# A change to a kernel

A Trainium2 kernel in Tile for eight cores. Each change is traced through the code before it is run; then its result is given, and at the end why.

## The inputs

From the reference program:

~~~python
kernel_name = 'mk_adaln_d1_jaxref_r8_c6b569'
~~~

The reference program's inputs, by name, type and shape, before any split over the cores:

~~~text
L0_attn_x: bfloat16 [16, 256, 256]
L0_attn_Wq: bfloat16 [256, 256]
L0_attn_bq: bfloat16 [256]
L0_attn_Wk: bfloat16 [256, 256]
L0_attn_bk: bfloat16 [256]
L0_attn_Wv: bfloat16 [256, 256]
L0_attn_bv: bfloat16 [256]
L0_attn_Wo: bfloat16 [256, 256]
L0_attn_bo: bfloat16 [256]
L0_attn_spiral_weight: bfloat16 [16]
L0_attn_helix_rotation: bfloat16 [256]
L0_ffn_gate_w: bfloat16 [256, 32]
L0_ffn_wg: bfloat16 [32, 256, 96]
L0_ffn_wu: bfloat16 [32, 256, 96]
L0_ffn_wd: bfloat16 [32, 96, 256]
L0_ffn_sg: bfloat16 [256, 192]
L0_ffn_su: bfloat16 [256, 192]
L0_ffn_sd: bfloat16 [192, 256]
L0_c: bfloat16 [16, 256]
L0_wmod: bfloat16 [256, 1536]
~~~

## The kernel

This version passes the check below.

~~~python
import numpy as np
import concourse.bass as bass
import concourse.tile as tile
from concourse import mybir
from concourse.kernels.custom_comms.mesh import tile_mesh_allgather_device
F32 = mybir.dt.float32
F16 = mybir.dt.float16
BF = mybir.dt.bfloat16
AF = mybir.ActivationFunctionType
ALU = mybir.AluOpType
AX = mybir.AxisListType
ET = mybir.EngineType
NB = 24
def input_shard_spec():
    return {
        "L0_attn_x": (("core_a", "core_b", "hbm"), None, None),
        "L0_c": (("core_a", "core_b", "hbm"), None),
    }
def _const16():
    ident = np.eye(128, dtype=np.float16)
    sel = np.zeros((128, 2, 128), np.float16)
    for e in range(2):
        for i in range(4):
            sel[32 * i + e, e, :] = 1
    ones = np.ones((128, 128), np.float16)
    return np.concatenate([ident, sel.reshape(128, 256), ones], axis=1)
def _const32():
    m = np.zeros((128, 2), np.float32)
    p = np.arange(128)
    for e in range(2):
        m[:, e] = ((p // 16) % 2 == e)
    return m
def kernel(tc, ins, outs):
    nc = tc.nc
    out = outs[0]
    g = {k.replace("L0_attn_", "").replace("L0_ffn_", "").replace("L0_", ""): v for k, v in ins.items()}
    c16_d = nc.inline_tensor(_const16(), name="c16")
    c32_d = nc.inline_tensor(_const32(), name="c32")
    with (
        tc.sbuf_pool(name="sb", bufs=1) as P,
        tc.sbuf_pool(name="wk", bufs=2) as W,
        tc.psum_pool(name="ps", bufs=1) as PS,
        tc.manual_schedule(engines={ET.PE, ET.Activation, ET.DVE, ET.Pool, ET.SP}),
    ):
        xs = P.tile([128, 4, 256], BF, name="xs")
        cT = P.tile([128, 2, 2], BF, name="cT")
        wmod = P.tile([128, 2, 1536], BF, name="wmod")
        c16 = P.tile([128, 512], F16, name="c16")
        c32 = P.tile([128, 2], F32, name="c32")
        vec = P.tile([128, 6, 2], BF, name="vec")
        wnat = P.tile([128, 4, 2, 256], BF, name="wnat")
        wg = P.tile([128, 2, 32, 96], BF, name="wg")
        wu = P.tile([128, 2, 32, 96], BF, name="wu")
        wd = P.tile([128, 24, 256], BF, name="wd")
        gw = P.tile([128, 2, 32], BF, name="gw")
        sg = P.tile([128, 2, 192], BF, name="sg")
        su = P.tile([128, 2, 192], BF, name="su")
        sd = P.tile([96, 2, 256], BF, name="sd")
        x2d = g["x"].rearrange("b s d -> (b s) d").rearrange("(k p) d -> p k d", p=128)
        wm = g["wmod"].rearrange("(p j) n -> p j n", j=2)
        def wload(eng, n, k):
            eng.dma_start(out=wnat[:, n], in_=g[k].rearrange("(j p) d -> p j d", p=128))
        def vload(n, k):
            nc.gpsimd.dma_start(out=vec[:, n], in_=g[k].rearrange("(j p) -> p j", p=128))
        nc.sync.dma_start(out=xs[:, 0:2], in_=x2d[:, 0:2])
        nc.scalar.dma_start(out=cT[:], in_=g["c"].rearrange("b (p j) -> p b j", j=2))
        nc.gpsimd.dma_start(out=c16[:], in_=c16_d[:])
        nc.scalar.dma_start(out=wmod[:, :, 0:512], in_=wm[:, :, 0:512])
        wload(nc.sync, 0, "Wq")
        wload(nc.sync, 1, "Wk")
        vload(0, "helix_rotation")
        sp = g["spiral_weight"]
        for j in range(2):
            nc.gpsimd.dma_start(
                out=vec[:, 5, j:j + 1],
                in_=sp[8 * j:8 * j + 8].unsqueeze(1).to_broadcast([8, 16]),
            )
        vload(1, "bq")
        vload(2, "bk")
        nc.gpsimd.dma_start(out=c32[:], in_=c32_d[:])
        wload(nc.sync, 2, "Wv")
        nc.sync.dma_start(out=xs[:, 2:4], in_=x2d[:, 2:4])
        nc.sync.dma_start(out=wmod[:, :, 512:1536], in_=wm[:, :, 512:1536])
        wload(nc.sync, 3, "Wo")
        for j in range(2):
            nc.sync.dma_start(out=wg[:, j], in_=g["wg"][:, 128 * j:128 * j + 128].rearrange("e p f -> p e f"))
            nc.sync.dma_start(out=wu[:, j], in_=g["wu"][:, 128 * j:128 * j + 128].rearrange("e p f -> p e f"))
        nc.sync.dma_start(out=gw[:], in_=g["gate_w"].rearrange("(j p) n -> p j n", p=128))
        nc.sync.dma_start(out=sg[:], in_=g["sg"].rearrange("(j p) n -> p j n", p=128))
        nc.sync.dma_start(out=su[:], in_=g["su"].rearrange("(j p) n -> p j n", p=128))
        nc.sync.dma_start(out=sd[:], in_=g["sd"].rearrange("(p j) n -> p j n", j=2))
        nc.sync.dma_start(out=wd[:], in_=g["wd"].rearrange("e f d -> (e f) d").rearrange("(p c) d -> p c d", c=24))
        ident = c16[:, 0:128]
        sel = c16[:, 128:384].rearrange("p (e k) -> p e k", e=2)
        ones = c16[:, 384:512]
        nhalf = P.tile([128, 2], F32, name="nhalf")
        warm = P.tile([128, 2], F32, name="warm")
        csF = P.tile([128, 2, 2], F32, name="csF")
        csT = P.tile([128, 2, 2, 2], F16, name="csT")
        y = P.tile([128, 2], F32, name="y")
        yr = P.tile([128, 2], F32, name="yr")
        f = P.tile([128, 2], F32, name="f")
        fE = P.tile([128, 2, 2], F32, name="fE")
        fb = P.tile([128, 2, 2], F32, name="fb")
        b32 = P.tile([128, 4, 2], F32, name="b32")
        mod = P.tile([128, 6, 2, 2], F32, name="mod")
        mlo = P.tile([128, 6, 2, 2], F32, name="mlo")
        WT = P.tile([128, 3, 2, 256], BF, name="WT")
        gaWo = P.tile([128, 2, 2, 256], F16, name="gaWo")
        dgb = P.tile([128, 2, 3, 2, 128], F16, name="dgb")
        gbb = P.tile([128, 2, 256], F32, name="gbb")
        gabo = P.tile([128, 2, 2], F32, name="gabo")
        hT = P.tile([128, 2, 512], F16, name="hT")
        qT = P.tile([128, 2, 2, 2, 256], F16, name="qT")
        kT = P.tile([128, 2, 2, 256], F16, name="kT")
        Va = P.tile([128, 4, 16, 17], F16, name="Va")
        mn = P.tile([128, 2, 2, 2, 128], BF, name="mn")
        aT = P.tile([128, 2, 2, 256], F16, name="aT")
        x2 = P.tile([128, 4, 256], F32, name="x2")
        h2T = P.tile([128, 2, 512], F16, name="h2T")
        C = P.tile([128, 512], BF, name="C")
        ao = P.tile([128, 2, 2, 2, 8, 16], F16, name="ao")
        acB = P.tile([128, 26, 256], BF, name="acB")
        yb = P.tile([128, 4, 256], BF, name="yb")
        allb = P.tile([128, 2, 8, 512], BF, name="allb")
        def ring(shape=(128, 2, 256), dt=F32, nm="r"):
            return PS.tile(list(shape), dt, name=nm, tag="r", bufs=6)
        def misc(shape, dt, nm):
            return PS.tile(list(shape), dt, name=nm, tag="m", bufs=1)
        nc.vector.memset(warm[:], 0.0)
        nc.gpsimd.memset(nhalf[:], -0.5)
        nc.vector.memset(mn[:], 0.0)
        nc.vector.memset(Va[:, :, :, 16:17], 1.0)
        nc.scalar.activation(warm[:], warm[:], AF.Silu)
        def ln1(b, eng):
            mv = W.tile([128, 2, 2], F32, name="mv1")
            for q in range(2):
                st = W.tile([128, 6], F32, name="st1")
                nc.vector.bn_stats(st[:], xs[:, 2 * b + q])
                nc.vector.bn_aggr(mv[:, q], st[:])
            ve = W.tile([128, 2], F32, name="ve1")
            rs = W.tile([128, 2], F32, name="rs1")
            nc.vector.tensor_scalar(ve[:], mv[:, :, 1], 1e-5, None, ALU.add)
            nc.gpsimd.tensor_tensor(rs[:], ve[:], nhalf[:], ALU.pow)
            return mv, rs
        def ln1_norm(b, mv, rs, eng):
            xh = W.tile([128, 2, 256], F16, name="xh")
            for q in range(2):
                eng.tensor_scalar(xh[:, q], xs[:, 2 * b + q], mv[:, q, 0:1], rs[:, q:q + 1], ALU.subtract, ALU.mult)
            return xh
        def ln1_T(b, xh):
            hp = ring((128, 2, 256), F16, "hp")
            for q in range(2):
                for j in range(2):
                    nc.tensor.transpose(hp[:, j, 128 * q:128 * q + 128], xh[:, q, 128 * j:128 * j + 128], ident)
            for j in range(2):
                nc.scalar.activation(hT[:, j, 256 * b:256 * b + 256], hp[:, j], AF.Identity, bias=mod[:, 0, j, b:b + 1], scale=mod[:, 1, j, b:b + 1])
        def wT(n):
            wp = ring(nm="wp")
            for jd in range(2):
                for jo in range(2):
                    nc.tensor.matmul(wp[:, jd, 128 * jo:128 * jo + 128], lhsT=wnat[:, n, jo, 128 * jd:128 * jd + 128], rhs=ident, start=True, stop=True)
            nc.scalar.copy(WT[:, n], wp[:])
        def proj_q(b, T, dve):
            hb = hT[:, :, 256 * b:256 * b + 256]
            qp = ring((128, 256), F32, "qp")
            for j in range(2):
                nc.tensor.matmul(qp[:], lhsT=WT[:, 0, j, 128 * T:128 * T + 128], rhs=hb[:, j], start=(j == 0), stop=(j == 1))
            nc.scalar.activation(qT[:, b, T, 0], qp[:], AF.Identity, bias=fb[:, 0, T:T + 1], scale=fE[:, 0, T:T + 1])
            if dve:
                nc.vector.tensor_scalar(qT[:, b, T, 1], qp[:], fE[:, 1, T:T + 1], fb[:, 1, T:T + 1], ALU.mult, ALU.add)
            else:
                nc.scalar.activation(qT[:, b, T, 1], qp[:], AF.Identity, bias=fb[:, 1, T:T + 1], scale=fE[:, 1, T:T + 1])
        def proj_k(b, T, dve):
            hb = hT[:, :, 256 * b:256 * b + 256]
            kp = ring((128, 256), F32, "kp")
            for j in range(2):
                nc.tensor.matmul(kp[:], lhsT=WT[:, 1, j, 128 * T:128 * T + 128], rhs=hb[:, j], start=(j == 0), stop=(j == 1))
            if dve:
                nc.vector.tensor_scalar(kT[:, b, T], kp[:], b32[:, 1, T:T + 1], None, ALU.add)
            else:
                nc.scalar.activation(kT[:, b, T], kp[:], AF.Identity, bias=b32[:, 1, T:T + 1])
        def proj_v(b):
            vp = ring(nm="vp")
            for k in range(2):
                for j in range(2):
                    nc.tensor.matmul(vp[:, k], lhsT=hT[:, j, 256 * b + 128 * k:256 * b + 128 * k + 128], rhs=WT[:, 2, j], start=(j == 0), stop=(j == 1))
            nc.scalar.copy(Va[:, 2 * b:2 * b + 2, :, 0:16], vp[:].rearrange("p k (h d) -> p k h d", h=16))
        def S(b, T, q):
            s = [ring(nm="s") for _ in range(4)]
            for e in range(2):
                for i in range(4):
                    nc.tensor.matmul(s[i][:, e], lhsT=qT[32 * i:32 * i + 32, b, T, e, 128 * q:128 * q + 128], rhs=kT[32 * i:32 * i + 32, b, T], start=True, stop=True)
            mq = mn[:, b, T, q].rearrange("p (i r) -> p i r", r=32)
            for i in range(4):
                nc.vector.tensor_reduce(mq[:, i, 0:2], s[i][:], axis=AX.X, op=ALU.max, negate=True)
        def M(b, T):
            mtp = misc([128, 256], F32, "mtp")
            for q in range(2):
                nc.tensor.matmul(mtp[:, 128 * q:128 * q + 128], lhsT=mn[:, b, T, q], rhs=ident, start=True, stop=True)
            mT = W.tile([128, 256], BF, name="mT")
            nc.scalar.copy(mT[:], mtp[:])
            pT = W.tile([128, 2, 4, 2, 256], F16, name="pT")
            return mT, pT
        def St(b, T, kb, mp):
            mT, pT = mp
            t = [ring(nm="t") for _ in range(4)]
            for e in range(2):
                for i in range(4):
                    nc.tensor.matmul(t[i][:, e], lhsT=kT[32 * i:32 * i + 32, b, T, 128 * kb:128 * kb + 128], rhs=qT[32 * i:32 * i + 32, b, T, e], start=True, stop=False)
                for i in range(4):
                    nc.tensor.matmul(t[i][:, e], lhsT=sel[32 * i:32 * i + 32, e], rhs=mT[32 * i:32 * i + 32], start=False, stop=True)
            for i in range(4):
                nc.scalar.activation(pT[:, kb, i], t[i][:], AF.Exp)
        def AV(b, T, mp):
            pT = mp[1]
            av = PS.tile([128, 2, 8, 17], F32, name="av", tag="av", bufs=1)
            for q in range(2):
                for i in range(4):
                    for e in range(2):
                        for kb in range(2):
                            nc.tensor.matmul(av[:, q, 2 * i + e], lhsT=pT[:, kb, i, e, 128 * q:128 * q + 128], rhs=Va[:, 2 * b + kb, 8 * T + 2 * i + e], start=(kb == 0), stop=(kb == 1))
            return av
        def norm(b, T, av):
            rec = W.tile([128, 2, 8], F32, name="rec")
            nc.vector.reciprocal(rec[:], av[:, :, :, 16])
            nc.vector.tensor_tensor(ao[:, b, T], av[:, :, :, 0:16], rec[:].unsqueeze(3).to_broadcast([128, 2, 8, 16]), ALU.mult)
        def aoT(b, T):
            ap = misc([128, 256], F16, "ap")
            for q in range(2):
                nc.tensor.transpose(ap[:, 128 * q:128 * q + 128], ao[:, b, T, q].rearrange("p h d -> p (h d)"), ident)
            nc.scalar.activation(aT[:, b, T], ap[:], AF.Identity, bias=b32[:, 2, T:T + 1])
        def outproj(b):
            xp = misc([128, 2, 256], F32, "xp")
            for q in range(2):
                nc.tensor.matmul(xp[:, q], lhsT=ident, rhs=xs[:, 2 * b + q], start=True, stop=False, skip_group_check=True)
                for jb in range(2):
                    nc.tensor.matmul(xp[:, q, 128 * jb:128 * jb + 128], lhsT=ones, rhs=dgb[:, b, 1, jb], start=False, stop=False, skip_group_check=True)
                for j in range(2):
                    nc.tensor.matmul(xp[:, q], lhsT=aT[:, b, j, 128 * q:128 * q + 128], rhs=gaWo[:, b, j], start=False, stop=(j == 1), skip_group_check=True)
            return xp
        def ln2(b, xp):
            mv = W.tile([128, 2, 2], F32, name="mv2")
            for q in range(2):
                st = W.tile([128, 6], F32, name="st2")
                nc.vector.bn_stats(st[:], xp[:, q])
                nc.vector.bn_aggr(mv[:, q], st[:])
            ve = W.tile([128, 2], F32, name="ve2")
            rs = W.tile([128, 2], F32, name="rs2")
            nc.vector.tensor_scalar(ve[:], mv[:, :, 1], 1e-5, None, ALU.add)
            nc.gpsimd.tensor_tensor(rs[:], ve[:], nhalf[:], ALU.pow)
            nc.scalar.copy(x2[:, 2 * b:2 * b + 2], xp[:])
            return mv, rs
        def ln2_norm(b, xp, mv, rs):
            xh = W.tile([128, 2, 256], F16, name="xh2")
            for q in range(2):
                nc.vector.tensor_scalar(xh[:, q], xp[:, q], mv[:, q, 0:1], rs[:, q:q + 1], ALU.subtract, ALU.mult)
            return xh
        def h2(b, xh):
            hp = misc([128, 2, 256], F16, "hp2")
            for q in range(2):
                for j in range(2):
                    nc.tensor.transpose(hp[:, j, 128 * q:128 * q + 128], xh[:, q, 128 * j:128 * j + 128], ident)
            for j in range(2):
                nc.scalar.activation(h2T[:, j, 256 * b:256 * b + 256], hp[:, j], AF.Identity, bias=mod[:, 3, j, b:b + 1], scale=mod[:, 4, j, b:b + 1])
        def logits(b):
            lp = misc([128, 2, 32], F32, "lp")
            for q in range(2):
                for j in range(2):
                    nc.tensor.matmul(lp[:, q], lhsT=h2T[:, j, 256 * b + 128 * q:256 * b + 128 * q + 128], rhs=gw[:, j], start=(j == 0), stop=(j == 1))
            sc = W.tile([128, 2, 32], F32, name="sc")
            nc.scalar.activation(sc[:], lp[:], AF.Exp, scale=-1.0)
            return sc
        def route(b, sc):
            nc.vector.tensor_scalar(sc[:], sc[:], 1.0, None, ALU.add)
            nc.vector.reciprocal(sc[:], sc[:])
            top = W.tile([128, 2, 8], F32, name="top")
            wt = W.tile([128, 2, 32], F32, name="wt")
            den = W.tile([128, 2], F32, name="den")
            wx = W.tile([128, 2, 32, 4], F16, name="wx")
            for q in range(2):
                nc.vector.max(top[:, q], sc[:, q])
            for q in range(2):
                nc.vector.scalar_tensor_tensor(wt[:, q], sc[:, q], top[:, q, 5:6], sc[:, q], ALU.is_ge, ALU.mult, accum_out=den[:, q:q + 1])
            nc.vector.tensor_scalar(den[:], den[:], 1e-20, None, ALU.add)
            nc.vector.reciprocal(den[:], den[:])
            for q in range(2):
                nc.vector.tensor_scalar(wx[:, q], wt[:, q].unsqueeze(2).to_broadcast([128, 32, 4]), den[:, q:q + 1], None, ALU.mult)
            return wx
        def ctr(b, wx):
            cp = misc([128, 256], F16, "cp")
            for q in range(2):
                nc.tensor.transpose(cp[:, 128 * q:128 * q + 128], wx[:, q].rearrange("p e r -> p (e r)"), ident)
            nc.vector.tensor_copy(C[:, 256 * b:256 * b + 256], cp[:])
        def gated(m):
            sgn = W.tile([128, 2, 2], F32, name="sgn")
            nc.vector.tensor_scalar(sgn[:], mod[:, m], 0.0, 2.0, ALU.is_ge, ALU.mult)
            nc.vector.scalar_tensor_tensor(mod[:, m], mod[:, m], -1.0, mod[:, m], ALU.mult, ALU.max)
            nc.vector.tensor_scalar(mod[:, m], mod[:, m], 0.25, None, ALU.max)
            nc.vector.scalar_tensor_tensor(mod[:, m], sgn[:], -1.0, mod[:, m], ALU.add, ALU.mult)
        def modcols(m0, m1):
            mp = ring((128, 6, 2, 4), F32, "mp")
            for m in range(m0, m1):
                for jb in range(2):
                    for j in range(2):
                        cols = wmod[:, j, 256 * m + 128 * jb:256 * m + 128 * jb + 128]
                        nc.tensor.matmul(mp[:, m, jb], lhsT=cols, rhs=csT[:, j].rearrange("p h b -> p (h b)"), start=(j == 0), stop=(j == 1))
            nc.vector.tensor_copy(mlo[:, m0:m1], mp[:, m0:m1, :, 2:4])
            nc.vector.tensor_tensor(mod[:, m0:m1], mp[:, m0:m1, :, 0:2], mlo[:, m0:m1], ALU.add)
        def diag(b, n, col):
            for jb in range(2):
                nc.gpsimd.tensor_scalar(dgb[:, b, n, jb], ident, col[:, jb, b:b + 1], None, ALU.mult)
        def gawo(b):
            wp = ring(nm="wp")
            for jd in range(2):
                for jo in range(2):
                    nc.tensor.matmul(wp[:, jd, 128 * jo:128 * jo + 128], lhsT=wnat[:, 3, jo, 128 * jd:128 * jd + 128], rhs=dgb[:, b, 0, jo], start=True, stop=True)
            nc.scalar.copy(gaWo[:, b], wp[:])
        mvA, rsA = ln1(0, nc.vector)
        nc.scalar.activation(csF[:], cT[:].rearrange("p b j -> p j b"), AF.Silu)
        nc.vector.tensor_copy(csT[:, :, 0], csF[:])
        nc.vector.tensor_tensor(csT[:, :, 1], csF[:], csT[:, :, 0], ALU.subtract)
        xhA = ln1_norm(0, mvA, rsA, nc.vector)
        MAGIC = 1.5 * 2.0 ** 23
        nc.vector.tensor_scalar(y[:], vec[:, 0], 1.0 / np.pi, None, ALU.mult)
        nc.vector.tensor_scalar(yr[:], y[:], MAGIC, -MAGIC, ALU.add, ALU.add)
        nc.vector.tensor_tensor(y[:], y[:], yr[:], ALU.subtract)
        nc.vector.tensor_scalar(y[:], y[:], 0.4999999, -0.4999999, ALU.min, ALU.max)
        wT(0)
        modcols(0, 2)
        nc.vector.tensor_scalar(mod[:, 1], mod[:, 1], 1.0, None, ALU.add)
        nc.scalar.activation(f[:], y[:], AF.Sin, scale=float(2 * np.pi))
        wT(1)
        ln1_T(0, xhA)
        nc.vector.scalar_tensor_tensor(f[:], f[:], 0.125, vec[:, 5], ALU.mult, ALU.mult)
        nc.vector.tensor_copy(b32[:, 0:2], vec[:, 1:3])
        for e in range(2):
            nc.vector.tensor_scalar(fE[:, e], f[:], c32[:, e:e + 1], None, ALU.mult)
            nc.vector.tensor_tensor(fb[:, e], fE[:, e], b32[:, 0], ALU.mult)
        proj_q(0, 0, True)
        proj_k(0, 0, True)
        proj_q(0, 1, False)
        proj_k(0, 1, False)
        vload(3, "bv")
        vload(4, "bo")
        S(0, 0, 0)
        mvB, rsB = ln1(1, nc.vector)
        S(0, 0, 1)
        wT(2)
        xhB = ln1_norm(1, mvB, rsB, nc.gpsimd)
        m0 = M(0, 0)
        St(0, 0, 0, m0)
        S(0, 1, 0)
        proj_v(0)
        St(0, 0, 1, m0)
        S(0, 1, 1)
        modcols(2, 6)
        gated(2)
        gated(5)
        nc.vector.tensor_scalar(mod[:, 4], mod[:, 4], 1.0, None, ALU.add)
        nc.vector.tensor_copy(b32[:, 2:4], vec[:, 3:5])
        for b in range(2):
            nc.vector.tensor_tensor(gabo[:, :, b], mod[:, 2, :, b], b32[:, 3], ALU.mult)
        diag(0, 0, mod[:, 2])
        diag(0, 1, gabo[:])
        diag(1, 0, mod[:, 2])
        diag(1, 1, gabo[:])
        diag(0, 2, mod[:, 5])
        diag(1, 2, mod[:, 5])
        ln1_T(1, xhB)
        for T in range(2):
            proj_q(1, T, False)
            proj_k(1, T, False)
        a0 = AV(0, 0, m0)
        m1 = M(0, 1)
        norm(0, 0, a0)
        St(0, 1, 0, m1)
        S(1, 0, 0)
        proj_v(1)
        aoT(0, 0)
        St(0, 1, 1, m1)
        S(1, 0, 1)
        a1 = AV(0, 1, m1)
        m2 = M(1, 0)
        norm(0, 1, a1)
        gawo(0)
        St(1, 0, 0, m2)
        S(1, 1, 0)
        aoT(0, 1)
        xpA = outproj(0)
        lA = ln2(0, xpA)
        St(1, 0, 1, m2)
        S(1, 1, 1)
        xh2A = ln2_norm(0, xpA, *lA)
        a2 = AV(1, 0, m2)
        norm(1, 0, a2)
        h2(0, xh2A)
        m3 = M(1, 1)
        St(1, 1, 0, m3)
        scA = logits(0)
        wxA = route(0, scA)
        aoT(1, 0)
        St(1, 1, 1, m3)
        gawo(1)
        ctr(0, wxA)
        a3 = AV(1, 1, m3)
        norm(1, 1, a3)
        gp = ring(nm="gp")
        for b in range(2):
            for jb in range(2):
                nc.tensor.matmul(gp[:, b, 128 * jb:128 * jb + 128], lhsT=ones, rhs=dgb[:, b, 2, jb], start=True, stop=True)
        nc.scalar.copy(gbb[:], gp[:])
        def block(b, n, fast=False):
            M_ = 96 if n < 2 else 128
            gu = ring(nm="gu")
            for z, src, sh in ((0, wg, sg), (1, wu, su)):
                for j in range(2):
                    if n < 2:
                        lw = sh[:, j, n:192:2]
                    else:
                        lw = src[:, j].rearrange("p e f -> p (e f)")[:, n - 2:3072:24]
                    nc.tensor.matmul(gu[0:M_, z], lhsT=lw, rhs=h2T[:, j, 256 * b:256 * b + 256], start=(j == 0), stop=(j == 1))
            si = W.tile([128, 256], BF, name="si", bufs=4)
            ac = acB[:, n] if b == 1 else W.tile([128, 256], BF, name="ac", bufs=6)[:]
            nc.scalar.activation(si[0:M_], gu[0:M_, 0], AF.Silu)
            if n < 2:
                nc.vector.tensor_tensor(ac[0:M_], si[0:M_], gu[0:M_, 1], ALU.mult)
                rhs = sd[:, n]
            else:
                sj = W.tile([128, 256], BF, name="sj", bufs=4)
                nc.vector.tensor_tensor(sj[:], si[:], gu[:, 1], ALU.mult)
                eng = nc.vector if fast else nc.gpsimd
                eng.tensor_tensor(ac[:], sj[:], C[:, 256 * b:256 * b + 256], ALU.mult)
                rhs = wd[:, n - 2]
            return ac, M_, rhs, n
        def down(ya, blk, qs):
            ac, M_, rhs, n = blk
            for q in qs:
                nc.tensor.matmul(ya[:, q], lhsT=ac[0:M_, 128 * q:128 * q + 128], rhs=rhs, start=(n == 0 and q == 0), stop=(n == 25), skip_group_check=True)
        def final(b, q, ya, eng):
            tb = 2 * b + q
            tmp = W.tile([128, 256], F32, name="tmp")
            nc.vector.tensor_tensor(tmp[:], ya[:, q], gbb[:, b], ALU.mult)
            eng.tensor_tensor(yb[:, tb], tmp[:], x2[:, tb], ALU.add)
        def send(b):
            tile_mesh_allgather_device(tc, allb[:, b], yb[:, 2 * b:2 * b + 2].rearrange("p k d -> p (k d)"), "R p f -> S p R f", replica_groups=[list(range(8))])
            for r in range(8):
                nc.sync.dma_start(out=out[2 * r + b].rearrange("(k p) d -> p k d", p=128), in_=allb[:, b, r].rearrange("p (k d) -> p k d", k=2))
        yaA = ring(nm="yaA")
        blks = []
        for n in range(26):
            blks.append(block(0, n))
            if n >= 3:
                down(yaA, blks[n - 3], (0, 1))
            if n == 0:
                aoT(1, 1)
            if n == 1:
                xpB = outproj(1)
                lB = ln2(1, xpB)
            if n == 3:
                xh2B = ln2_norm(1, xpB, *lB)
            if n == 5:
                h2(1, xh2B)
            if n == 7:
                scB = logits(1)
            if n == 9:
                wxB = route(1, scB)
            if n == 12:
                ctr(1, wxB)
        yaB = ring(nm="yaB")
        blkB = []
        for n in range(26):
            blkB.append(block(1, n, fast=n > 22))
            if n < 3:
                down(yaA, blks[23 + n], (0, 1))
            else:
                down(yaB, blkB[n - 3], (0,))
            if n == 4:
                for q in range(2):
                    final(0, q, yaA, nc.gpsimd)
        for n in range(23, 26):
            down(yaB, blkB[n], (0,))
        for n in range(26):
            down(yaB, blkB[n], (1,))
        for q in range(2):
            final(1, q, yaB, nc.vector)
        send(0)
        send(1)
~~~

## The check

Each version is built for the chip and then run in the instruction-level simulator with its race detector on. The run must end, and the outputs must be finite and agree with the reference within bounds. A version can fail by a data race, a semaphore race, a deadlock, NaN or inf, wrong values, a read of memory that it has not written, or a refusal by the build. The simulator fills memory that was never written with NaN and refuses most reads of bytes that still belong to an earlier tile. Tile gives a tile its slot at its first write; tiles of one tag take their slots in the order in which the code first writes them, while other ready work may be reordered; a deadlock over slots is found when the kernel is built.

## Change 1, to the kernel above

~~~diff
--- before.py
+++ after.py
@@ -23,19 +23,15 @@
         for i in range(4):
             sel[32 * i + e, e, :] = 1
     ones = np.ones((128, 128), np.float16)
-    return np.concatenate([ident, sel.reshape(128, 256), ones], axis=1)
-def _const32():
-    m = np.zeros((128, 2), np.float32)
-    p = np.arange(128)
+    mask = np.zeros((128, 2), np.float16)
     for e in range(2):
-        m[:, e] = ((p // 16) % 2 == e)
-    return m
+        mask[:, e] = (np.arange(128) // 16) % 2 == e
+    return np.concatenate([ident, sel.reshape(128, 256), ones, mask], axis=1)
 def kernel(tc, ins, outs):
     nc = tc.nc
     out = outs[0]
     g = {k.replace("L0_attn_", "").replace("L0_ffn_", "").replace("L0_", ""): v for k, v in ins.items()}
     c16_d = nc.inline_tensor(_const16(), name="c16")
-    c32_d = nc.inline_tensor(_const32(), name="c32")
     with (
         tc.sbuf_pool(name="sb", bufs=1) as P,
         tc.sbuf_pool(name="wk", bufs=2) as W,
@@ -45,8 +41,7 @@
         xs = P.tile([128, 4, 256], BF, name="xs")
         cT = P.tile([128, 2, 2], BF, name="cT")
         wmod = P.tile([128, 2, 1536], BF, name="wmod")
-        c16 = P.tile([128, 512], F16, name="c16")
-        c32 = P.tile([128, 2], F32, name="c32")
+        c16 = P.tile([128, 514], F16, name="c16")
         vec = P.tile([128, 6, 2], BF, name="vec")
         wnat = P.tile([128, 4, 2, 256], BF, name="wnat")
         wg = P.tile([128, 2, 32, 96], BF, name="wg")
@@ -58,30 +53,31 @@
         sd = P.tile([96, 2, 256], BF, name="sd")
         x2d = g["x"].rearrange("b s d -> (b s) d").rearrange("(k p) d -> p k d", p=128)
         wm = g["wmod"].rearrange("(p j) n -> p j n", j=2)
-        def wload(eng, n, k):
-            eng.dma_start(out=wnat[:, n], in_=g[k].rearrange("(j p) d -> p j d", p=128))
-        def vload(n, k):
-            nc.gpsimd.dma_start(out=vec[:, n], in_=g[k].rearrange("(j p) -> p j", p=128))
+        def wload(n, k):
+            nc.sync.dma_start(out=wnat[:, n], in_=g[k].rearrange("(j p) d -> p j d", p=128))
+        def vload(eng, n, k):
+            eng.dma_start(out=vec[:, n], in_=g[k].rearrange("(j p) -> p j", p=128))
         nc.sync.dma_start(out=xs[:, 0:2], in_=x2d[:, 0:2])
         nc.scalar.dma_start(out=cT[:], in_=g["c"].rearrange("b (p j) -> p b j", j=2))
         nc.gpsimd.dma_start(out=c16[:], in_=c16_d[:])
         nc.scalar.dma_start(out=wmod[:, :, 0:512], in_=wm[:, :, 0:512])
-        wload(nc.sync, 0, "Wq")
-        wload(nc.sync, 1, "Wk")
-        vload(0, "helix_rotation")
+        vload(nc.sync, 0, "helix_rotation")
+        wload(0, "Wq")
         sp = g["spiral_weight"]
         for j in range(2):
             nc.gpsimd.dma_start(
                 out=vec[:, 5, j:j + 1],
                 in_=sp[8 * j:8 * j + 8].unsqueeze(1).to_broadcast([8, 16]),
             )
-        vload(1, "bq")
-        vload(2, "bk")
-        nc.gpsimd.dma_start(out=c32[:], in_=c32_d[:])
-        wload(nc.sync, 2, "Wv")
+        wload(1, "Wk")
+        vload(nc.sync, 1, "bq")
+        vload(nc.sync, 2, "bk")
+        wload(2, "Wv")
         nc.sync.dma_start(out=xs[:, 2:4], in_=x2d[:, 2:4])
+        vload(nc.sync, 3, "bv")
+        vload(nc.sync, 4, "bo")
         nc.sync.dma_start(out=wmod[:, :, 512:1536], in_=wm[:, :, 512:1536])
-        wload(nc.sync, 3, "Wo")
+        wload(3, "Wo")
         for j in range(2):
             nc.sync.dma_start(out=wg[:, j], in_=g["wg"][:, 128 * j:128 * j + 128].rearrange("e p f -> p e f"))
             nc.sync.dma_start(out=wu[:, j], in_=g["wu"][:, 128 * j:128 * j + 128].rearrange("e p f -> p e f"))
@@ -93,6 +89,7 @@
         ident = c16[:, 0:128]
         sel = c16[:, 128:384].rearrange("p (e k) -> p e k", e=2)
         ones = c16[:, 384:512]
+        mask = c16[:, 512:514]
         nhalf = P.tile([128, 2], F32, name="nhalf")
         warm = P.tile([128, 2], F32, name="warm")
         csF = P.tile([128, 2, 2], F32, name="csF")
@@ -123,16 +120,20 @@
         acB = P.tile([128, 26, 256], BF, name="acB")
         yb = P.tile([128, 4, 256], BF, name="yb")
         allb = P.tile([128, 2, 8, 512], BF, name="allb")
-        def ring(shape=(128, 2, 256), dt=F32, nm="r"):
-            return PS.tile(list(shape), dt, name=nm, tag="r", bufs=6)
-        def misc(shape, dt, nm):
-            return PS.tile(list(shape), dt, name=nm, tag="m", bufs=1)
+        s4 = PS.tile([128, 4, 2, 256], F32, name="s4")
+        t2 = PS.tile([128, 2, 2, 256], F32, name="t2")
+        rr = [0]
+        def bank():
+            rr[0] += 1
+            return s4[:, rr[0] % 4]
+        def misc(dt=F32, n=256, nm="m"):
+            return PS.tile([128, n], dt, name=nm, tag="m", bufs=2)
         nc.vector.memset(warm[:], 0.0)
         nc.gpsimd.memset(nhalf[:], -0.5)
         nc.vector.memset(mn[:], 0.0)
         nc.vector.memset(Va[:, :, :, 16:17], 1.0)
         nc.scalar.activation(warm[:], warm[:], AF.Silu)
-        def ln1(b, eng):
+        def ln1_stats(b):
             mv = W.tile([128, 2, 2], F32, name="mv1")
             for q in range(2):
                 st = W.tile([128, 6], F32, name="st1")
@@ -149,71 +150,77 @@
                 eng.tensor_scalar(xh[:, q], xs[:, 2 * b + q], mv[:, q, 0:1], rs[:, q:q + 1], ALU.subtract, ALU.mult)
             return xh
         def ln1_T(b, xh):
-            hp = ring((128, 2, 256), F16, "hp")
-            for q in range(2):
-                for j in range(2):
-                    nc.tensor.transpose(hp[:, j, 128 * q:128 * q + 128], xh[:, q, 128 * j:128 * j + 128], ident)
             for j in range(2):
-                nc.scalar.activation(hT[:, j, 256 * b:256 * b + 256], hp[:, j], AF.Identity, bias=mod[:, 0, j, b:b + 1], scale=mod[:, 1, j, b:b + 1])
-        def wT(n):
-            wp = ring(nm="wp")
-            for jd in range(2):
-                for jo in range(2):
-                    nc.tensor.matmul(wp[:, jd, 128 * jo:128 * jo + 128], lhsT=wnat[:, n, jo, 128 * jd:128 * jd + 128], rhs=ident, start=True, stop=True)
-            nc.scalar.copy(WT[:, n], wp[:])
-        def proj_q(b, T, dve):
+                hp = misc(F16, 256, "hp")
+                for q in range(2):
+                    nc.tensor.transpose(hp[:, 128 * q:128 * q + 128], xh[:, q, 128 * j:128 * j + 128], ident)
+                nc.scalar.activation(hT[:, j, 256 * b:256 * b + 256], hp[:], AF.Identity, bias=mod[:, 0, j, b:b + 1], scale=mod[:, 1, j, b:b + 1])
+        def wT(n, start=False):
+            if start:
+                wp = bank()
+                for jd in range(2):
+                    for jo in range(2):
+                        nc.tensor.matmul(wp[:, jd, 128 * jo:128 * jo + 128], lhsT=wnat[:, n, jo, 128 * jd:128 * jd + 128], rhs=ident, start=True, stop=True)
+                nc.scalar.copy(WT[:, n], wp)
+            else:
+                for jd in range(2):
+                    wp = misc(nm="wp")
+                    for jo in range(2):
+                        nc.tensor.matmul(wp[:, 128 * jo:128 * jo + 128], lhsT=wnat[:, n, jo, 128 * jd:128 * jd + 128], rhs=ident, start=True, stop=True)
+                    nc.scalar.copy(WT[:, n, jd], wp[:])
+        def proj_q(b, T, dve=False, start=False):
             hb = hT[:, :, 256 * b:256 * b + 256]
-            qp = ring((128, 256), F32, "qp")
+            qp = bank()[:, 0] if start else misc(nm="qp")[:]
             for j in range(2):
-                nc.tensor.matmul(qp[:], lhsT=WT[:, 0, j, 128 * T:128 * T + 128], rhs=hb[:, j], start=(j == 0), stop=(j == 1))
-            nc.scalar.activation(qT[:, b, T, 0], qp[:], AF.Identity, bias=fb[:, 0, T:T + 1], scale=fE[:, 0, T:T + 1])
+                nc.tensor.matmul(qp, lhsT=WT[:, 0, j, 128 * T:128 * T + 128], rhs=hb[:, j], start=(j == 0), stop=(j == 1))
+            nc.scalar.activation(qT[:, b, T, 0], qp, AF.Identity, bias=fb[:, 0, T:T + 1], scale=fE[:, 0, T:T + 1])
             if dve:
-                nc.vector.tensor_scalar(qT[:, b, T, 1], qp[:], fE[:, 1, T:T + 1], fb[:, 1, T:T + 1], ALU.mult, ALU.add)
+                nc.vector.tensor_scalar(qT[:, b, T, 1], qp, fE[:, 1, T:T + 1], fb[:, 1, T:T + 1], ALU.mult, ALU.add)
             else:
-                nc.scalar.activation(qT[:, b, T, 1], qp[:], AF.Identity, bias=fb[:, 1, T:T + 1], scale=fE[:, 1, T:T + 1])
-        def proj_k(b, T, dve):
+                nc.scalar.activation(qT[:, b, T, 1], qp, AF.Identity, bias=fb[:, 1, T:T + 1], scale=fE[:, 1, T:T + 1])
+        def proj_k(b, T, dve=False, start=False):
             hb = hT[:, :, 256 * b:256 * b + 256]
-            kp = ring((128, 256), F32, "kp")
+            kp = bank()[:, 0] if start else misc(nm="kp")[:]
             for j in range(2):
-                nc.tensor.matmul(kp[:], lhsT=WT[:, 1, j, 128 * T:128 * T + 128], rhs=hb[:, j], start=(j == 0), stop=(j == 1))
+                nc.tensor.matmul(kp, lhsT=WT[:, 1, j, 128 * T:128 * T + 128], rhs=hb[:, j], start=(j == 0), stop=(j == 1))
             if dve:
-                nc.vector.tensor_scalar(kT[:, b, T], kp[:], b32[:, 1, T:T + 1], None, ALU.add)
+                nc.vector.tensor_scalar(kT[:, b, T], kp, b32[:, 1, T:T + 1], None, ALU.add)
             else:
-                nc.scalar.activation(kT[:, b, T], kp[:], AF.Identity, bias=b32[:, 1, T:T + 1])
-        def proj_v(b):
-            vp = ring(nm="vp")
-            for k in range(2):
-                for j in range(2):
-                    nc.tensor.matmul(vp[:, k], lhsT=hT[:, j, 256 * b + 128 * k:256 * b + 128 * k + 128], rhs=WT[:, 2, j], start=(j == 0), stop=(j == 1))
-            nc.scalar.copy(Va[:, 2 * b:2 * b + 2, :, 0:16], vp[:].rearrange("p k (h d) -> p k h d", h=16))
-        def S(b, T, q):
-            s = [ring(nm="s") for _ in range(4)]
-            for e in range(2):
-                for i in range(4):
-                    nc.tensor.matmul(s[i][:, e], lhsT=qT[32 * i:32 * i + 32, b, T, e, 128 * q:128 * q + 128], rhs=kT[32 * i:32 * i + 32, b, T], start=True, stop=True)
+                nc.scalar.activation(kT[:, b, T], kp, AF.Identity, bias=b32[:, 1, T:T + 1])
+        def proj_v(b, k):
+            vp = misc(nm="vp")
+            for j in range(2):
+                nc.tensor.matmul(vp[:], lhsT=hT[:, j, 256 * b + 128 * k:256 * b + 128 * k + 128], rhs=WT[:, 2, j], start=(j == 0), stop=(j == 1))
+            nc.scalar.copy(Va[:, 2 * b + k, :, 0:16], vp[:].rearrange("p (h d) -> p h d", h=16))
+        def S(u, k):
+            b, T, q, e = u // 2, u % 2, k // 2, k % 2
+            for i in range(4):
+                nc.tensor.matmul(s4[:, i, e], lhsT=qT[32 * i:32 * i + 32, b, T, e, 128 * q:128 * q + 128], rhs=kT[32 * i:32 * i + 32, b, T], start=True, stop=True)
             mq = mn[:, b, T, q].rearrange("p (i r) -> p i r", r=32)
-            for i in range(4):
-                nc.vector.tensor_reduce(mq[:, i, 0:2], s[i][:], axis=AX.X, op=ALU.max, negate=True)
-        def M(b, T):
-            mtp = misc([128, 256], F32, "mtp")
+            nc.vector.tensor_reduce(mq[:, :, e], s4[:, :, e], axis=AX.X, op=ALU.max, negate=True)
+        def M(u):
+            b, T = u // 2, u % 2
+            mtp = misc(nm="mtp")
             for q in range(2):
                 nc.tensor.matmul(mtp[:, 128 * q:128 * q + 128], lhsT=mn[:, b, T, q], rhs=ident, start=True, stop=True)
             mT = W.tile([128, 256], BF, name="mT")
             nc.scalar.copy(mT[:], mtp[:])
             pT = W.tile([128, 2, 4, 2, 256], F16, name="pT")
             return mT, pT
-        def St(b, T, kb, mp):
-            mT, pT = mp
-            t = [ring(nm="t") for _ in range(4)]
-            for e in range(2):
-                for i in range(4):
-                    nc.tensor.matmul(t[i][:, e], lhsT=kT[32 * i:32 * i + 32, b, T, 128 * kb:128 * kb + 128], rhs=qT[32 * i:32 * i + 32, b, T, e], start=True, stop=False)
-                for i in range(4):
-                    nc.tensor.matmul(t[i][:, e], lhsT=sel[32 * i:32 * i + 32, e], rhs=mT[32 * i:32 * i + 32], start=False, stop=True)
-            for i in range(4):
-                nc.scalar.activation(pT[:, kb, i], t[i][:], AF.Exp)
-        def AV(b, T, mp):
-            pT = mp[1]
+        mps = {}
+        def St(u, k):
+            b, T, kb, e, h = u // 2, u % 2, k // 4, (k // 2) % 2, k % 2
+            mT, pT = mps[u]
+            for i2 in range(2):
+                i = 2 * h + i2
+                nc.tensor.matmul(t2[:, i2, h], lhsT=kT[32 * i:32 * i + 32, b, T, 128 * kb:128 * kb + 128], rhs=qT[32 * i:32 * i + 32, b, T, e], start=True, stop=False, skip_group_check=True)
+            for i2 in range(2):
+                i = 2 * h + i2
+                nc.tensor.matmul(t2[:, i2, h], lhsT=sel[32 * i:32 * i + 32, e], rhs=mT[32 * i:32 * i + 32], start=False, stop=True, skip_group_check=True)
+            nc.scalar.activation(pT[:, kb, 2 * h:2 * h + 2, e], t2[:, :, h], AF.Exp)
+        def AV(u):
+            b, T = u // 2, u % 2
+            pT = mps[u][1]
             av = PS.tile([128, 2, 8, 17], F32, name="av", tag="av", bufs=1)
             for q in range(2):
                 for i in range(4):
@@ -221,55 +228,54 @@
                         for kb in range(2):
                             nc.tensor.matmul(av[:, q, 2 * i + e], lhsT=pT[:, kb, i, e, 128 * q:128 * q + 128], rhs=Va[:, 2 * b + kb, 8 * T + 2 * i + e], start=(kb == 0), stop=(kb == 1))
             return av
-        def norm(b, T, av):
+        def norm(u, av):
+            b, T = u // 2, u % 2
             rec = W.tile([128, 2, 8], F32, name="rec")
             nc.vector.reciprocal(rec[:], av[:, :, :, 16])
             nc.vector.tensor_tensor(ao[:, b, T], av[:, :, :, 0:16], rec[:].unsqueeze(3).to_broadcast([128, 2, 8, 16]), ALU.mult)
-        def aoT(b, T):
-            ap = misc([128, 256], F16, "ap")
+        def aoT(u):
+            b, T = u // 2, u % 2
+            ap = misc(F16, 256, "ap")
             for q in range(2):
                 nc.tensor.transpose(ap[:, 128 * q:128 * q + 128], ao[:, b, T, q].rearrange("p h d -> p (h d)"), ident)
             nc.scalar.activation(aT[:, b, T], ap[:], AF.Identity, bias=b32[:, 2, T:T + 1])
-        def outproj(b):
-            xp = misc([128, 2, 256], F32, "xp")
-            for q in range(2):
-                nc.tensor.matmul(xp[:, q], lhsT=ident, rhs=xs[:, 2 * b + q], start=True, stop=False, skip_group_check=True)
-                for jb in range(2):
-                    nc.tensor.matmul(xp[:, q, 128 * jb:128 * jb + 128], lhsT=ones, rhs=dgb[:, b, 1, jb], start=False, stop=False, skip_group_check=True)
-                for j in range(2):
-                    nc.tensor.matmul(xp[:, q], lhsT=aT[:, b, j, 128 * q:128 * q + 128], rhs=gaWo[:, b, j], start=False, stop=(j == 1), skip_group_check=True)
-            return xp
-        def ln2(b, xp):
+        def outproj(b, q):
+            xp = misc(nm="xp")
+            nc.tensor.matmul(xp[:], lhsT=ident, rhs=xs[:, 2 * b + q], start=True, stop=False, skip_group_check=True)
+            for jb in range(2):
+                nc.tensor.matmul(xp[:, 128 * jb:128 * jb + 128], lhsT=ones, rhs=dgb[:, b, 1, jb], start=False, stop=False, skip_group_check=True)
+            for j in range(2):
+                nc.tensor.matmul(xp[:], lhsT=aT[:, b, j, 128 * q:128 * q + 128], rhs=gaWo[:, b, j], start=False, stop=(j == 1), skip_group_check=True)
+            nc.scalar.copy(x2[:, 2 * b + q], xp[:])
+        def ln2(b):
             mv = W.tile([128, 2, 2], F32, name="mv2")
             for q in range(2):
                 st = W.tile([128, 6], F32, name="st2")
-                nc.vector.bn_stats(st[:], xp[:, q])
+                nc.vector.bn_stats(st[:], x2[:, 2 * b + q])
                 nc.vector.bn_aggr(mv[:, q], st[:])
             ve = W.tile([128, 2], F32, name="ve2")
             rs = W.tile([128, 2], F32, name="rs2")
             nc.vector.tensor_scalar(ve[:], mv[:, :, 1], 1e-5, None, ALU.add)
             nc.gpsimd.tensor_tensor(rs[:], ve[:], nhalf[:], ALU.pow)
-            nc.scalar.copy(x2[:, 2 * b:2 * b + 2], xp[:])
             return mv, rs
-        def ln2_norm(b, xp, mv, rs):
+        def ln2_norm(b, mv, rs):
             xh = W.tile([128, 2, 256], F16, name="xh2")
             for q in range(2):
-                nc.vector.tensor_scalar(xh[:, q], xp[:, q], mv[:, q, 0:1], rs[:, q:q + 1], ALU.subtract, ALU.mult)
+                nc.vector.tensor_scalar(xh[:, q], x2[:, 2 * b + q], mv[:, q, 0:1], rs[:, q:q + 1], ALU.subtract, ALU.mult)
             return xh
         def h2(b, xh):
-            hp = misc([128, 2, 256], F16, "hp2")
+            for j in range(2):
+                hp = misc(F16, 256, "hp2")
+                for q in range(2):
+                    nc.tensor.transpose(hp[:, 128 * q:128 * q + 128], xh[:, q, 128 * j:128 * j + 128], ident)
+                nc.scalar.activation(h2T[:, j, 256 * b:256 * b + 256], hp[:], AF.Identity, bias=mod[:, 3, j, b:b + 1], scale=mod[:, 4, j, b:b + 1])
+        def logits(b):
+            lp = misc(F32, 64, "lp")
             for q in range(2):
                 for j in range(2):
-                    nc.tensor.transpose(hp[:, j, 128 * q:128 * q + 128], xh[:, q, 128 * j:128 * j + 128], ident)
-            for j in range(2):
-                nc.scalar.activation(h2T[:, j, 256 * b:256 * b + 256], hp[:, j], AF.Identity, bias=mod[:, 3, j, b:b + 1], scale=mod[:, 4, j, b:b + 1])
-        def logits(b):
-            lp = misc([128, 2, 32], F32, "lp")
-            for q in range(2):
-                for j in range(2):
-                    nc.tensor.matmul(lp[:, q], lhsT=h2T[:, j, 256 * b + 128 * q:256 * b + 128 * q + 128], rhs=gw[:, j], start=(j == 0), stop=(j == 1))
+                    nc.tensor.matmul(lp[:, 32 * q:32 * q + 32], lhsT=h2T[:, j, 256 * b + 128 * q:256 * b + 128 * q + 128], rhs=gw[:, j], start=(j == 0), stop=(j == 1))
             sc = W.tile([128, 2, 32], F32, name="sc")
-            nc.scalar.activation(sc[:], lp[:], AF.Exp, scale=-1.0)
+            nc.scalar.activation(sc[:].rearrange("p q e -> p (q e)"), lp[:], AF.Exp, scale=-1.0)
             return sc
         def route(b, sc):
             nc.vector.tensor_scalar(sc[:], sc[:], 1.0, None, ALU.add)
@@ -288,10 +294,10 @@
                 nc.vector.tensor_scalar(wx[:, q], wt[:, q].unsqueeze(2).to_broadcast([128, 32, 4]), den[:, q:q + 1], None, ALU.mult)
             return wx
         def ctr(b, wx):
-            cp = misc([128, 256], F16, "cp")
+            cp = misc(F16, 256, "cp")
             for q in range(2):
                 nc.tensor.transpose(cp[:, 128 * q:128 * q + 128], wx[:, q].rearrange("p e r -> p (e r)"), ident)
-            nc.vector.tensor_copy(C[:, 256 * b:256 * b + 256], cp[:])
+            nc.scalar.copy(C[:, 256 * b:256 * b + 256], cp[:])
         def gated(m):
             sgn = W.tile([128, 2, 2], F32, name="sgn")
             nc.vector.tensor_scalar(sgn[:], mod[:, m], 0.0, 2.0, ALU.is_ge, ALU.mult)
@@ -299,7 +305,7 @@
             nc.vector.tensor_scalar(mod[:, m], mod[:, m], 0.25, None, ALU.max)
             nc.vector.scalar_tensor_tensor(mod[:, m], sgn[:], -1.0, mod[:, m], ALU.add, ALU.mult)
         def modcols(m0, m1):
-            mp = ring((128, 6, 2, 4), F32, "mp")
+            mp = misc(F32, 48, "mp")[:].rearrange("p (m j c) -> p m j c", m=6, j=2)
             for m in range(m0, m1):
                 for jb in range(2):
                     for j in range(2):
@@ -311,108 +317,142 @@
             for jb in range(2):
                 nc.gpsimd.tensor_scalar(dgb[:, b, n, jb], ident, col[:, jb, b:b + 1], None, ALU.mult)
         def gawo(b):
-            wp = ring(nm="wp")
             for jd in range(2):
+                wp = misc(nm="wp")
                 for jo in range(2):
-                    nc.tensor.matmul(wp[:, jd, 128 * jo:128 * jo + 128], lhsT=wnat[:, 3, jo, 128 * jd:128 * jd + 128], rhs=dgb[:, b, 0, jo], start=True, stop=True)
-            nc.scalar.copy(gaWo[:, b], wp[:])
-        mvA, rsA = ln1(0, nc.vector)
+                    nc.tensor.matmul(wp[:, 128 * jo:128 * jo + 128], lhsT=wnat[:, 3, jo, 128 * jd:128 * jd + 128], rhs=dgb[:, b, 0, jo], start=True, stop=True)
+                nc.scalar.copy(gaWo[:, b, jd], wp[:])
+        mvA, rsA = ln1_stats(0)
         nc.scalar.activation(csF[:], cT[:].rearrange("p b j -> p j b"), AF.Silu)
         nc.vector.tensor_copy(csT[:, :, 0], csF[:])
         nc.vector.tensor_tensor(csT[:, :, 1], csF[:], csT[:, :, 0], ALU.subtract)
+        wT(0, True)
+        modcols(0, 2)
+        nc.vector.tensor_scalar(mod[:, 1], mod[:, 1], 1.0, None, ALU.add)
         xhA = ln1_norm(0, mvA, rsA, nc.vector)
         MAGIC = 1.5 * 2.0 ** 23
         nc.vector.tensor_scalar(y[:], vec[:, 0], 1.0 / np.pi, None, ALU.mult)
         nc.vector.tensor_scalar(yr[:], y[:], MAGIC, -MAGIC, ALU.add, ALU.add)
         nc.vector.tensor_tensor(y[:], y[:], yr[:], ALU.subtract)
         nc.vector.tensor_scalar(y[:], y[:], 0.4999999, -0.4999999, ALU.min, ALU.max)
-        wT(0)
-        modcols(0, 2)
-        nc.vector.tensor_scalar(mod[:, 1], mod[:, 1], 1.0, None, ALU.add)
+        wT(1, True)
+        ln1_T(0, xhA)
         nc.scalar.activation(f[:], y[:], AF.Sin, scale=float(2 * np.pi))
-        wT(1)
-        ln1_T(0, xhA)
+        nc.scalar.activation(warm[:], warm[:], AF.Exp)
         nc.vector.scalar_tensor_tensor(f[:], f[:], 0.125, vec[:, 5], ALU.mult, ALU.mult)
         nc.vector.tensor_copy(b32[:, 0:2], vec[:, 1:3])
-        for e in range(2):
-            nc.vector.tensor_scalar(fE[:, e], f[:], c32[:, e:e + 1], None, ALU.mult)
-            nc.vector.tensor_tensor(fb[:, e], fE[:, e], b32[:, 0], ALU.mult)
-        proj_q(0, 0, True)
-        proj_k(0, 0, True)
-        proj_q(0, 1, False)
-        proj_k(0, 1, False)
-        vload(3, "bv")
-        vload(4, "bo")
-        S(0, 0, 0)
-        mvB, rsB = ln1(1, nc.vector)
-        S(0, 0, 1)
+        nc.vector.tensor_tensor(fE[:], f[:].unsqueeze(1).to_broadcast([128, 2, 2]), mask.unsqueeze(2).to_broadcast([128, 2, 2]), ALU.mult)
+        nc.vector.tensor_tensor(fb[:], fE[:], b32[:, 0].unsqueeze(1).to_broadcast([128, 2, 2]), ALU.mult)
+        proj_q(0, 0, True, True)
+        proj_k(0, 0, True, True)
+        proj_q(0, 1, False, True)
+        proj_k(0, 1, False, True)
+        S(0, 0)
+        S(0, 1)
+        mvB, rsB = ln1_stats(1)
+        S(0, 2)
         wT(2)
+        S(0, 3)
         xhB = ln1_norm(1, mvB, rsB, nc.gpsimd)
-        m0 = M(0, 0)
-        St(0, 0, 0, m0)
-        S(0, 1, 0)
-        proj_v(0)
-        St(0, 0, 1, m0)
-        S(0, 1, 1)
+        S(1, 0)
+        proj_v(0, 0)
+        mps[0] = M(0)
         modcols(2, 6)
+        S(1, 1)
+        proj_v(0, 1)
+        St(0, 0)
+        St(0, 1)
+        S(1, 2)
         gated(2)
-        gated(5)
-        nc.vector.tensor_scalar(mod[:, 4], mod[:, 4], 1.0, None, ALU.add)
         nc.vector.tensor_copy(b32[:, 2:4], vec[:, 3:5])
         for b in range(2):
             nc.vector.tensor_tensor(gabo[:, :, b], mod[:, 2, :, b], b32[:, 3], ALU.mult)
+        ln1_T(1, xhB)
+        St(0, 2)
+        St(0, 3)
         diag(0, 0, mod[:, 2])
         diag(0, 1, gabo[:])
+        S(1, 3)
+        gated(5)
+        nc.vector.tensor_scalar(mod[:, 4], mod[:, 4], 1.0, None, ALU.add)
+        St(0, 4)
+        proj_q(1, 0)
+        St(0, 5)
+        proj_k(1, 0)
+        St(0, 6)
+        St(0, 7)
         diag(1, 0, mod[:, 2])
         diag(1, 1, gabo[:])
         diag(0, 2, mod[:, 5])
         diag(1, 2, mod[:, 5])
-        ln1_T(1, xhB)
-        for T in range(2):
-            proj_q(1, T, False)
-            proj_k(1, T, False)
-        a0 = AV(0, 0, m0)
-        m1 = M(0, 1)
-        norm(0, 0, a0)
-        St(0, 1, 0, m1)
-        S(1, 0, 0)
-        proj_v(1)
-        aoT(0, 0)
-        St(0, 1, 1, m1)
-        S(1, 0, 1)
-        a1 = AV(0, 1, m1)
-        m2 = M(1, 0)
-        norm(0, 1, a1)
+        S(2, 0)
+        mps[1] = M(1)
+        S(2, 1)
+        St(1, 0)
+        proj_q(1, 1)
+        St(1, 1)
+        a0 = AV(0)
+        norm(0, a0)
+        S(2, 2)
+        proj_k(1, 1)
+        St(1, 2)
+        proj_v(1, 0)
+        St(1, 3)
+        S(2, 3)
         gawo(0)
-        St(1, 0, 0, m2)
-        S(1, 1, 0)
-        aoT(0, 1)
-        xpA = outproj(0)
-        lA = ln2(0, xpA)
-        St(1, 0, 1, m2)
-        S(1, 1, 1)
-        xh2A = ln2_norm(0, xpA, *lA)
-        a2 = AV(1, 0, m2)
-        norm(1, 0, a2)
+        St(1, 4)
+        proj_v(1, 1)
+        St(1, 5)
+        aoT(0)
+        S(3, 0)
+        St(1, 6)
+        St(1, 7)
+        mps[2] = M(2)
+        S(3, 1)
+        St(2, 0)
+        St(2, 1)
+        a1 = AV(1)
+        norm(1, a1)
+        S(3, 2)
+        aoT(1)
+        St(2, 2)
+        St(2, 3)
+        outproj(0, 0)
+        outproj(0, 1)
+        S(3, 3)
+        lA = ln2(0)
+        St(2, 4)
+        St(2, 5)
+        xh2A = ln2_norm(0, *lA)
+        St(2, 6)
+        St(2, 7)
+        gawo(1)
+        mps[3] = M(3)
         h2(0, xh2A)
-        m3 = M(1, 1)
-        St(1, 1, 0, m3)
+        St(3, 0)
+        St(3, 1)
+        a2 = AV(2)
+        norm(2, a2)
         scA = logits(0)
+        St(3, 2)
+        St(3, 3)
         wxA = route(0, scA)
-        aoT(1, 0)
-        St(1, 1, 1, m3)
-        gawo(1)
+        aoT(2)
+        St(3, 4)
+        St(3, 5)
         ctr(0, wxA)
-        a3 = AV(1, 1, m3)
-        norm(1, 1, a3)
-        gp = ring(nm="gp")
+        St(3, 6)
+        St(3, 7)
         for b in range(2):
+            gp = misc(nm="gp")
             for jb in range(2):
-                nc.tensor.matmul(gp[:, b, 128 * jb:128 * jb + 128], lhsT=ones, rhs=dgb[:, b, 2, jb], start=True, stop=True)
-        nc.scalar.copy(gbb[:], gp[:])
+                nc.tensor.matmul(gp[:, 128 * jb:128 * jb + 128], lhsT=ones, rhs=dgb[:, b, 2, jb], start=True, stop=True)
+            nc.scalar.copy(gbb[:, b], gp[:])
+        a3 = AV(3)
+        norm(3, a3)
         def block(b, n, fast=False):
             M_ = 96 if n < 2 else 128
-            gu = ring(nm="gu")
+            gu = bank()
             for z, src, sh in ((0, wg, sg), (1, wu, su)):
                 for j in range(2):
                     if n < 2:
@@ -446,19 +486,20 @@
             tile_mesh_allgather_device(tc, allb[:, b], yb[:, 2 * b:2 * b + 2].rearrange("p k d -> p (k d)"), "R p f -> S p R f", replica_groups=[list(range(8))])
             for r in range(8):
                 nc.sync.dma_start(out=out[2 * r + b].rearrange("(k p) d -> p k d", p=128), in_=allb[:, b, r].rearrange("p (k d) -> p k d", k=2))
-        yaA = ring(nm="yaA")
+        yaA = t2[:, 0]
         blks = []
         for n in range(26):
             blks.append(block(0, n))
             if n >= 3:
                 down(yaA, blks[n - 3], (0, 1))
             if n == 0:
-                aoT(1, 1)
+                aoT(3)
             if n == 1:
-                xpB = outproj(1)
-                lB = ln2(1, xpB)
+                outproj(1, 0)
+                outproj(1, 1)
+                lB = ln2(1)
             if n == 3:
-                xh2B = ln2_norm(1, xpB, *lB)
+                xh2B = ln2_norm(1, *lB)
             if n == 5:
                 h2(1, xh2B)
             if n == 7:
@@ -467,7 +508,7 @@
                 wxB = route(1, scB)
             if n == 12:
                 ctr(1, wxB)
-        yaB = ring(nm="yaB")
+        yaB = t2[:, 1]
         blkB = []
         for n in range(26):
             blkB.append(block(1, n, fast=n > 22))
~~~

### Trace

1. Hunks in diff order.
 - `_const16` gains two mask columns, `c32` goes, and `c16` becomes `[128, 514]`.
 - The small vector loads move from the Pool queue to `nc.sync`, `bv` and `bo` included.
 - PSUM: `ring` (tag "r", bufs=6) goes. `s4 [128,4,2,256]` F32, `t2 [128,2,2,256]` F32 and `bank()` over `s4` arrive. `misc` goes to `[128, n]`, n at most 256, tag "m", bufs 1 to 2. Tag "av" stays with bufs=1.
 - `ln1_T`, `wT` (unless `start`), `proj_v`, `h2`, `gawo` and `outproj` are cut into 256-column halves.
 - `S` takes (u, k) and writes `s4[:, i, e]`. `St` takes (u, k) and writes `t2[:, i2, h]`.
 - `ln2` and `ln2_norm` read `x2`, not PSUM. `ctr` copies on ScalarE.
 - `fE` and `fb` are built by broadcast operands, and the attention schedule is interleaved.
 - `yaA`/`yaB` become `t2[:, 0]`/`t2[:, 1]`; `gu` becomes `bank()`.

2. Mask. The concatenation is 128 + 256 + 128 + 2 = 514 columns, equal to the tile. `mask = c16[:, 512:514]` is written by the one `c16` DMA. The `fE` operands are `f` as [128, e broadcast, 2] and `mask.unsqueeze(2)` as [128, 2, T broadcast]. Output (e, T) = f[T]·mask[e], the old loop's product. Masks 0 and 1 are exact in fp16.

3. Loads. Does every vector land before it is read? `vec[:, 0]`, `vec[:, 1:3]` and `vec[:, 3:5]` all have their `vload` earlier in program text than their reads, and the dependency tracking adds the waits. `vec[:, 5]` stays on Pool. SP may issue plain loads. Closed.

4. PSUM space. One partition holds 8 banks of 2 KiB.
 - Before: "r" 6 × 2048 B = 6 banks, "m" 1, "av" 2·8·17·4 = 1088 B in 1 bank. Sum 8, exactly full.
 - After: `s4` is 4·2·256·4 = 8192 B = 4 banks. `t2` is 2·2·256·4 = 4096 B = 2 banks. "av" is 1 bank.
 - "m": the largest tile is 256·4 = 1024 B with bufs=2. PSUM tiles are padded to one bank, so the two slots take 2 banks.
 - Sum 4 + 2 + 2 + 1 = 9 banks, 18432 B against 16384 B.

5. Could the total still fit? Raw bytes are 8192 + 4096 + 2048 + 1088 = 15424 B, and with both "m" slots in one bank the sum would be 8 banks. That appears to be the count behind cutting every `misc` tile to 256 columns. It needs two live tiles in one bank, which the slot padding rules out. Could lifetimes save a bank? All four tags belong to the single pool `PS`, which stays open through the kernel. `s4` is used from `wT(0, True)` to the last `gu`, and `t2` from `St(0, 0)` to `final(1, 1)`. "m" and "av" are used between. Without `offset=`, a tag does not lend its slots to another. The pool needs 9 banks.

6. `S`. Row tile i always writes bank i of `s4`. For k=0, four matmuls write e=0, then the reduce reads `s4[:, :, 0]`, [128,4,256], into `mq[:, :, 0]`, [128,4]. For k=1 the same with e=1. No group accumulates across calls, so `start=True` clearing the whole bank harms nothing. The next write waits for the reduce through same-bank tracking.

7. `St`. At k=0 (h=0), i=0 and 1 use rows 0 and 32 and banks 0 and 1 of `t2`. At k=1 (h=1), i=2 and 3 use rows 64 and 96 and the same two banks. Does anything hold the row-64 matmul into bank 0 behind the row-0 `sel` matmul into bank 0? The PSUM page of the Trainium skill says two TensorE writes from different row tiles of one tiling mode into one bank and quadrant collide. Queue order alone is not enough. An ACT `Exp` reads `t2[:, :, 0]` after the k=0 matmuls, and k=1 writes those banks' other halves. Bank-level tracking makes St(0,1)'s first write wait for that read, which follows both `sel` matmuls. With that wait the pair is ordered. Within one call, each bank sees one row tile only. The accumulate pair also survives: k=1's `start=True` clears bits after k=0's group has ended.

8. `bank()` against `S`. Start-up `wT`, `proj_q` and `proj_k` use full-row matmuls on rotating `s4` banks. ScalarE and VectorE readers follow, so the first `S` waits on those reads. The `gu` groups for z=0 and z=1 are sequential within a bank.

9. `down`. For `yaA`, n=0, q=0 starts and clears bank 0; q=1 has `start=False` onto clear bits, so it overwrites. The middle trips add, and n=25 ends. `yaB` runs q=0 over all n, then q=1 onto bits cleared by its single start. Sound.

10. Rotating SBUF tiles. pT has bufs=2: u=2 is first written at `St(2, 0)`, after `AV(0)`; u=3 at `St(3, 0)`, after `AV(1)`. mT of u=2 is written after `St(0, 7)`. Each `misc` tile is drained by the copy following it. No slot cycle appears.

11. Order of sources. `proj_v(1, *)` precede `AV(2)`; `gawo(0)` precedes `outproj(0, 0)`; `S(3, 3)` precedes `M(3)`; `x2` is written by `outproj` before `ln2` reads it. The `modcols` view is 6·2·4 = 48 columns, matching its tile. All hold.

12. Weighing. The dataflow traces clean; the same-bank row-tile pair in step 7 is closed by the ScalarE read. The space total is certain on every schedule and is met while the kernel is built: 9 banks are asked for and 8 exist. The remaining doubt is whether this pool packs two 1 KiB slots in one bank. The forecast is a refusal for lack of PSUM space.

Verdict before the run: the build refuses it (chance of passing: 12 in 100).

### Result

The version was refused by the build.

~~~text
ValueError: Not enough space for pool "ps" with 18 kb per partition, max_allocated=0 in MemoryType.PSUM. There was 8 banks left
Pool allocated at kernel.py:38
~~~

## Trying a fix

Step 4 found this: its 9 banks are the message's "18 kb per partition" for pool "ps", against "8 banks left". The patch must free one bank; tag "m" is the place, because `bufs=2` added it, while `s4`, `t2` and "av" need theirs whole.

~~~diff
--- before.py
+++ after.py
@@ -128,5 +128,5 @@
             return s4[:, rr[0] % 4]
         def misc(dt=F32, n=256, nm="m"):
-            return PS.tile([128, n], dt, name=nm, tag="m", bufs=2)
+            return PS.tile([128, n], dt, name=nm, tag="m", bufs=1)
         nc.vector.memset(warm[:], 0.0)
         nc.gpsimd.memset(nhalf[:], -0.5)
~~~

The pool becomes 4 + 2 + 1 + 1 = 8 banks, exactly 16 KiB. The new risk is a slot cycle on the single "m" slot. Each `misc` tile is read out by ScalarE or VectorE before the next is written, and those readers need nothing that TensorE produces later, so none is expected. `St` and `S` keep their own banks. A fault hidden behind the refusal, in the row-tile writes or the reordered schedule, remains the main doubt. Chance of passing: 86 in 100.

The patched version passed the check.

The run confirms that the pool fits in 8 banks and that the single "m" slot brings neither a deadlock nor a fault that the check reports; nothing was run on a chip. The patch cures the fault for the check. It gives up the second `misc` slot, and so the chance for TensorE to fill one `misc` tile while the previous one is still being read. The rest of the change stays.

## Why change 1 failed

The deciding rule is that every PSUM slot is padded to a whole bank, so a tag costs at least its `bufs` in banks however small its tiles are. The message's total confirms the padding, and the 8 banks per partition stand in the Trainium skill's PSUM page. Before the change, the six "r" slots, one "m" slot and one "av" slot filled the pool exactly, with no bank to spare for another slot.

On a chip. The build refuses this version, so no program exists and nothing reaches a chip.

The trace in hindsight. The forecast was right, and step 4 decided it. Step 5 tried the count that would have fitted, 15424 B with both "m" slots in one bank, and rejected it because of the padding. The refusal settles the doubt left in step 12: the pool does not pack two 1 KiB slots in one bank. Steps 6 to 9 on `s4`, `t2` and the `down` groups concern code that the patch leaves alone, and the patched version's pass in the simulator agrees with them. The last two sentences of step 10 hold with one "m" slot too: each `misc` tile is drained by its own readers, and no slot cycle appeared.

To carry over. When a change rebuilds a PSUM pool from smaller tiles or raises `bufs`, add up whole banks per slot, not bytes: two half-bank slots of one tag cost two banks, whereas two half-bank parts of one declared one-bank tile cost one.
